# A change to a kernel

A Trainium2 kernel in raw Bass. Each change is traced through the code before it is run; then its result is given, and at the end why.

## The inputs

From the reference program:

~~~python
kernel_name = 'mk_decoder_preln_d2_seqx_r8_1fea44'
~~~

The reference program's inputs, by name, type and shape:

~~~text
x: float32 [4, 256, 256]
ctx_1024: float32 [4, 256, 128]
L0_attn_Wq: float32 [256, 256]
L0_attn_Wk: float32 [64, 256]
L0_attn_Wv: float32 [64, 256]
L0_attn_Wo: float32 [256, 256]
L0_xattn_in_proj_w: float32 [256, 128]
L0_xattn_conv_w: float32 [256, 1, 4]
L0_xattn_conv_b: float32 [256]
L0_xattn_x_proj_w: float32 [40, 256]
L0_xattn_dt_proj_w: float32 [256, 8]
L0_xattn_dt_proj_b: float32 [256]
L0_xattn_A_log: float32 [256, 16]
L0_xattn_D: float32 [256]
L0_ffn_gate_w: float32 [704, 256]
L0_ffn_up_w: float32 [704, 256]
L0_ffn_down_w: float32 [256, 704]
L0_ffn_gate_s: float32 [704]
L0_ffn_up_s: float32 [704]
L0_ffn_down_s: float32 [256]
L1_attn_w_qkv: float32 [3072, 256]
L1_attn_w_o: float32 [256, 2048]
L1_attn_qn_g: float32 [128]
L1_attn_qn_b: float32 [128]
L1_attn_kn_g: float32 [128]
L1_attn_kn_b: float32 [128]
L1_xattn_in_proj_w: float32 [256, 128]
L1_xattn_conv_w: float32 [256, 4]
L1_xattn_conv_b: float32 [256]
L1_xattn_x_proj_w: float32 [40, 256]
L1_xattn_dt_proj_w: float32 [256, 8]
L1_xattn_dt_proj_b: float32 [256]
L1_xattn_A_log: float32 [256, 16]
L1_xattn_D: float32 [256]
L1_ffn_Wr: float32 [32, 256]
L1_ffn_br: float32 [32]
L1_ffn_W1: float32 [32, 128, 256]
L1_ffn_W2: float32 [32, 256, 128]
L1_ffn_Ws1: float32 [256, 256]
L1_ffn_Ws2: float32 [256, 256]
~~~

## The kernel

This version passes the check below. Parts that the changes do not touch are left out, as marked.

~~~python
from contextlib import ExitStack
import concourse.bass as bass
import numpy as np
from concourse import mybir
F32 = mybir.dt.float32
BF16 = mybir.dt.bfloat16
F32R = mybir.dt.float32r
I32 = mybir.dt.int32
ALU = mybir.AluOpType
ACT = mybir.ActivationFunctionType
AX = mybir.AxisListType
P = 128
B, S, HID = 4, 256, 256
T = B * S
NT = T // P
# ... lines 16 to 27 left out
H1, KV1, D1 = 16, 4, 128
REP1 = H1 // KV1
NQ1, NK1 = H1 * D1, KV1 * D1
# ... lines 31 to 36 left out
WRING = 4
# ... lines 38 to 62 left out
    def wait(self, mark=None):
# ... lines 64 to 67 left out
def build(nc, io, out):
    ctx = ExitStack()
    with ctx:
# ... lines 71 to 74 left out
        X = sb("X", [P, NT, HID])
# ... lines 76 to 103 left out
        batch = lambda b: slice(S * b, S * b + S)
        pair = lambda pr: slice(HALF * pr, HALF * pr + HALF)
# ... lines 106 to 114 left out
        identb = sb("identb", [P, P], BF16)
        mask0 = sb("mask0", [P, W0 + P], BF16)
        mask1 = sb("mask1", [P, 3 * P], BF16)
        tabs = sb("tabs", [P, 6, 2, D1])
# ... lines 119 to 170 left out
        rope1 = ar(32, 8 * D1).rearrange("p (i h d) -> p i h d", i=4, h=2)
        gains = ar(36, 8 * D1).rearrange("p (i d) -> p i d", i=8)
        SQ = ar(0, 1024).rearrange("p (t n) -> p t n", t=2)
        JA = [ar(4 + 8 * s, 1024).rearrange("p (t n) -> p t n", t=2) for s in range(2)]
        JB = ar(8, 1024).rearrange("p (t n) -> p t n", t=2)
        KT = [ar(16 + 4 * s, 1024).rearrange("p (h q) -> p h q", h=KV1) for s in range(2)]
        QT = [ar(24 + 4 * s, 1024).rearrange("p (h q) -> p h q", h=REP1) for s in range(2)]
        V1 = [ar(32 + 4 * s, 1024).rearrange("p (t n) -> p t n", t=2) for s in range(2)]
        P1 = [ar(40 + 1.5 * s, 384) for s in range(2)]
        PT1 = [ar(43 + 1.5 * s, 384) for s in range(2)]
        aT1 = [ar(46 + s, 256) for s in range(2)]
        jst = sb("jst", [P, 2, 3, 8])
        nm1 = sb("nm1", [P, 2, 2])
        sum1 = sb("sum1", [P, 2, 2])
        rc1 = sb("rc1", [P, 2, 2])
# ... lines 186 to 192 stand in the diff
        MG = [ar(24 + 4 * s, T) for s in range(2)]
        MH = [ar(32 + 4 * s, T) for s in range(2)]
        gT = ar(40, T)[0:E, :]
        rET = ar(44, T)[0:E, :]
        at = [0]
        def router(*shape):
            n = int(np.prod(shape))
            at[0] += n
            z = arena[:, at[0] - n:at[0]]
            return z if len(shape) == 1 else z.rearrange("p (t n) -> p t n", t=shape[0])
        rS, rW, rGate = router(NT, E), router(NT, E), router(NT, E)
        rg = [router(NT * G) for i in range(6)]
# ... lines 205 to 208 left out
        ps = ctx.enter_context(nc.psum_tensor("ps", [P, 8, 512], F32))
        bc_dram = nc.dram_tensor("bc_dram", [2, DS, 2, HALF], F32, kind="Internal").ap()
        bcq_dram = nc.dram_tensor("bcq_dram", [B, DS, 2, S], F32, kind="Internal").ap()
        gate_dram = nc.dram_tensor("gate_dram", [E, T], F32, kind="Internal").ap()
        ld = {n: sem("ld_" + n) for n in ("ctx", "pk0", "pk1", "dtw0", "skip", "x", "ident", "masks", "rope0", "rope1", "wqkv0",
                                          "wo0", "ffn", "wdn", "wqkv1", "wo1", "shared", "route")}
        ld_bc = [sem(f"ld_bc{s}") for s in range(SB_LOADS)]
        ld_bq = ld_bc + [sem(f"ld_bq{s}") for s in range(SB_LOADS, QRING)]
        bq_base = [16 * LAYER_STEPS // SB_LOADS] * SB_LOADS + [0] * (QRING - SB_LOADS)
        bq_count = lambda q: bq_base[q % QRING] + 16 * (q // QRING + 1)
        ld_we = [sem(f"ld_we{s}") for s in range(WRING)]
        ld_gb = [sem(f"ld_gb{s}") for s in range(WRING)]
        names = """act_chain dve_chain pool_chain init lw_ready conv_mm conv_tanh u_half u_ready xdbl_mm xdbl_copied bc_stored0 bc_stored1
# ... lines 222 to 229 stand in the diff
        block = ctx.enter_context(nc.Block())
        bands = lambda a: a.rearrange("p (b s) -> p b s", b=B)
        xr = io["x"].rearrange("b (h p) d -> p (b h) d", p=P)
        outr = out.rearrange("b (h p) d -> p (b h) d", p=P)
        XN_ATT0, XN_GATE0, XN_FFN, XN_ATT1, XN_GATE1 = 2, 4, 6, 10, 12
        XN = {0: 0, 1: XN_ATT0, 2: XN_GATE0, 3: XN_FFN, 4: XN_ATT1, 5: XN_GATE1}
        TR_LNS = [0, 2, 3, 5]
        TR_BANK = [(4, 6), (0, 2), (0, 4), (0, 2)]
        CONV_BANK = [0, 4]
        DBU_BANK = 4
        ACC_BANK = 6
# ... lines 241 to 243 left out
        def _(sp):
            sp.dma_start(ctxp[:], io["ctxp"]).then_inc(ld["ctx"], 16)
            sp.dma_start(pk[0][:], io["pk0"]).then_inc(ld["pk0"], 16)
            sp.dma_start(X[:], xr).then_inc(ld["x"], 16)
# ... lines 248 to 253 left out
            sp.dma_start(identb[:], io["identb"]).then_inc(ld["masks"], 16)
            sp.dma_start(mask0[:], io["mask0"]).then_inc(ld["masks"], 16)
            sp.dma_start(mask1[:], io["mask1"]).then_inc(ld["masks"], 16)
# ... lines 257 to 291 left out
            sp.wait_ge(s["job_mm"], len(JOB))
            sp.wait_ge(s["v_mm"], B)
# ... lines 294 to 307 left out
            for hf in range(2):
                sp.wait_ge(s["x_new"], XN_GATE1 + 1 + hf)
                sp.dma_start(outr[:, 4 * hf:4 * hf + 4, :], X[:, 4 * hf:4 * hf + 4, :]).then_inc(s["out_done"], 16)
            sp.wait_ge(s["out_done"], 32)
        @block.gpsimd
        def _(pool):
# ... lines 314 to 321 left out
            def ln_rstd(L, halves=(0, 1)):
                for hf in halves:
                    z = slice(4 * hf, 4 * hf + 4)
                    pool.wait_ge(s["ln_mv"], NT * L + 4 * hf + 4)
                    ch.link(gp.tensor_scalar(lnve[:, z], lnmv[:, z, 1], 1e-5, None, ALU.add))
# ... lines 327 to 334 left out
            def zero_cols(l, slot):
                k = 3 if l else 0
                if slot == 0:
# ... lines 338 to 342 left out
                gp.memset(dA[slot][:].rearrange("p d (b s) -> p (d b) s", b=B)[:, :, 0:1], 0.0).then_inc(s["da_cols_zero"], 1)
# ... lines 344 to 361 left out
            for i in range(NI):
                m = mlen(i)
                gp.tensor_tensor(WDN[0:m, i, :], WDN[0:m, i, :], dsc[0:m, :], ALU.mult).then_inc(s["wdn_ready"], 1)
            pool.wait_ge(s["w1_mean"], 1)
            for c in range(HC):
                w = WB[:, c, 0:NQ1 + NK1].rearrange("p (h d) -> p h d", d=D1)
                gp.tensor_tensor(w, w, wmean[:, c, :].unsqueeze(2).broadcast_to([P, H1 + KV1, D1]), ALU.add).then_inc(s["w1_centered"], 1)
            zero_cols(1, 0)
            zero_cols(1, 1)
            for q in range(8):
                times_cq(q)
            ln_rstd(3, (0,))
            for q in range(8, Q_IN_FFN):
# ... lines 375 to 386 stand in the diff
            times_cq(QSTEPS - 1)
            ln_rstd(4)
            def w_low(x, src):
                slot = x % WRING
                gp.tensor_tensor(Wl[:, slot, :], src, Wh[:, slot, :].bitcast(F32), ALU.subtract).then_inc(s["w_lo"], 1)
            def hid_low(p):
                gp.tensor_tensor(MHl[:, p, :], MH[p], MHh[:, p, :].bitcast(F32), ALU.subtract).then_inc(s["m_lo"], 1)
            for x in range(2):
                pool.wait_ge(s["w_hi"], x + 1)
                w_low(x, WS[x])
            ln_rstd(5)
            pool.wait_ge(s["h_hi"], 2)
            z = slice(512, 1024)
# ... lines 400 to 419 left out
        def _(act):
# ... lines 421 to 467 left out
            def d_u(k):
# ... lines 469 to 471 left out
                for d in range(DT):
                    last = sc.mul(ACC[:, d, pair(pr)], U[:, d, pair(pr)], skip[:, l, d:d + 1])
                last.then_inc(s["skip_ready"], 1)
            def neg_a(l):
# ... lines 476 to 480 left out
                sc.mul(negA[:], negA[:], -1.0).then_inc(s["nega_ready"], 1)
# ... lines 482 to 522 left out
            softplus_ln(0)
            conv_tanh(1, 1)
            for d in range(DT):
                u_half(1, d)
            ln_tr_copy(0)
            step = iter(range(LAYER_STEPS))
            def steps_to(n):
                for k in step:
                    ssm_da(k)
                    if k == PAIR_STEPS + RING - 1:
                        y_copy(0)
                    if k >= n:
# ... lines 535 to 549 stand in the diff
            steps_to(7)
            act.wait_ge(s["rope0_done"], 1)
            for g in range(KV0):
                c = H0 * D0 + D0 * g
                sc.copy(K40[:, :, g, :].rearrange("p t (r d) -> p t r d", d=D0),
                        Q0[:, :, c:c + D0].unsqueeze(2).broadcast_to([P, NT, 4, D0])).then_inc(s["k4_ready"], 1)
            for g in range(KV0):
                c = NQK0 + D0 * g
                sc.copy(V0[:, :, (D0 + 1) * g:(D0 + 1) * g + D0], Q0[:, :, c:c + D0]).then_inc(s["v0_ready"], 1)
            for i in range(8):
                act.wait_ge(s["tr0_mm"], i + 1)
                g, part, hf = i // 4, (i // 2) % 2, i % 2
# ... lines 562 to 574 left out
            for u in range(UNITS0):
# ... lines 576 to 590 left out
                steps_to(AT0_AT[u] + 1)
            pv0_copy(UNITS0 - 1)
            steps_to(LAYER_STEPS - 1)
# ... lines 594 to 609 left out
            for j in range(2 * NI):
                m = mlen(j // 2)
                act.wait_ge(s["f_mm"], j + 1)
                act.wait_ge(s["fsc_ready"], 1)
                if j >= 2:
                    act.wait_ge(s["f_hid"], 2 * (j - 1))
                sc.activation(fth[j % 2][0:m, :], ps[0:m, 2 * (j % 2), :], ACT.Tanh,
                              scale=fsc[0:m, 2, j // 2:j // 2 + 1]).then_inc(s["f_tanh"], 1)
# ... lines 618 to 623 left out
                    softplus(3)
                if j == PREP_DT + 2:
                    softplus_ln(2)
                    softplus_ln(3)
                if j == PREP_DT + 5:
                    d_u(2)
                    d_u(3)
                if j in FFN_SSM_AT:
                    ssm_daq(next(step))
                    ssm_daq(next(step))
            for q in step:
                ssm_daq(q)
# ... lines 636 to 645 stand in the diff
                act.wait_ge(s["job_tr_mm"], 2 * j + x + 1)
                if i == 0 and b >= 2:
                    act.wait_ge(s["s1_mm"], H1 * (b - 1))
                if i > 0 and 4 * b + i - 1 >= 2:
                    act.wait_ge(s["s1_mm"], 4 * (4 * b + i - 2))
                sc.copy(dst[:, 2 * x:2 * x + 2, :].rearrange("p a b -> p (a b)"), ps[:, job_bank(j) + x, :]).then_inc(s["job_tr_copied"], 1)
            def v_copy(b):
                act.wait_ge(s["v_mm"], b + 1)
                if b >= 2:
                    act.wait_ge(s["pv1_mm"], H1 * (b - 1))
                k = v_bank(b)
                sc.copy(V1[b % 2], ps[:, k:k + 2, :]).then_inc(s["v_copied"], 1)
            def exp1(u):
                p = u % 2
                act.wait_ge(s["s1_max"], u + 1)
                if u >= 2:
                    act.wait_ge(s["pt1_mm"], u - 1)
                sc.activation(P1[p][:, 0:P], ps[:, 2 + p, 0:P], ACT.Exp, bias=nm1[:, p, 0:1],
# ... lines 664 to 669 stand in the diff
                    act.wait_ge(s["pv1_mm"], u - 1)
                sc.copy(PT1[u % 2], ps[:, 4, 0:3 * P]).then_inc(s["pt1_copied"], 1)
            def at_copy(u):
                act.wait_ge(s["pv1_mm"], u + 1)
                if u >= 2:
                    act.wait_ge(s["o1_mm"], u - 1)
                sc.copy(aT1[u % 2], ps[:, 4, 0:S]).then_inc(s["at1_copied"], 1)
            for kind, a in ATT1_PLAN:
                if kind == "vc":
                    v_copy(a)
                elif kind == "ln1":
                    ln_tr_copy(2, (1,))
                elif kind == "wo1":
                    act.wait_ge(s["fd_mm"], 4)
                    act.dma_start(WO1, io["wo1"]).then_inc(ld["wo1"], 16)
                elif kind == "sq":
                    job_sq(JOB[a])
                elif kind == "trc":
# ... lines 688 to 693 stand in the diff
                    at_copy(a)
                elif kind == "da":
                    ssm_daq(a[0], (a[1],))
                elif kind == "y":
                    yq_copy(a)
            gate_tanh(1)
            def w_high(x, src):
                sc.copy(Wh[:, x % WRING, :], src).then_inc(s["w_hi"], 1)
            act.wait_ge(ld["shared"], 32)
            for x in range(2):
                w_high(x, WS[x])
            for x in range(2, 4):
# ... lines 706 to 708 left out
            for hf in range(2):
                act.wait_ge(s["ln_tr_dve"], 6 + hf + 1)
                act.wait_ge(s["ln_tr_act"], 6 + hf + 1)
                z = slice(512 * hf, 512 * hf + 512)
# ... lines 713 to 718 left out
            sc.mul(BR, BR, -1.0).then_inc(s["r_bias"], 1)
# ... lines 720 to 722 left out
            for x in range(2):
# ... lines 724 to 726 left out
                sc.activation(MH[x], MR[x], ACT.Square).then_inc(s["m_sq"], 1)
# ... lines 728 to 752 left out
        def _(dve):
# ... lines 754 to 764 left out
            def u_half0(d):
                dve.wait_ge(s["conv_tanh"], d + 1)
                return ch.step(v.tensor_scalar(DU[:, d, pair(0)], ps[:, CONV_BANK[0] + d, :], pk[0][:, PK_CB + d:PK_CB + d + 1], 0.5,
                                               ALU.add, ALU.mult))
            def u_calc(k, d, mark=None):
# ... lines 770 to 775 left out
                v.scalar_tensor_tensor(U[:, d, pair(pr)], DEL[:, d, pair(pr)], 1.0, DU[:, d, pair(pr)], ALU.add,
                                       ALU.mult).then_inc(s["u_ready"], 1)
            def delta_max0():
                for d in range(DT):
                    dve.wait_ge(s["sp_abs"], d + 1)
                    ch.step(v.tensor_scalar(DEL[:, d, pair(0)], ps[:, CONV_BANK[0] + d, :], pk[0][:, PK_DB + d:PK_DB + d + 1], 0.0,
                                            ALU.add, ALU.max))
            def delta_round(k):
# ... lines 784 to 786 left out
                if k == 0:
                    ch.link(v.tensor_scalar(one, e, 1.0, None, ALU.add))
# ... lines 789 to 792 left out
                ch.link(v.scalar_tensor_tensor(flat(one), flat(one), -1.0, flat(e), ALU.add, ALU.subtract))
                ch.step(v.tensor_tensor(DEL[:, :, pair(pr)], DEL[:, :, pair(pr)], one, ALU.subtract))
            def delta_sum(k):
# ... lines 796 to 798 left out
                v.tensor_tensor(DEL[:, :, pair(pr)], DEL[:, :, pair(pr)], temps(k)[2], ALU.add).then_inc(s["delta_ready"], 1)
# ... lines 800 to 817 left out
            def ssm_scan(g):
# ... lines 819 to 822 left out
                v.tensor_tensor_scan(f(h), f(a), f(dbu(g)), 0.0, ALU.mult, ALU.add).then_inc(s["scan_done"], 1)
# ... lines 824 to 830 left out
            def ssm_step(g):
                ssm_dbu(g)
                ssm_scan(g)
# ... lines 834 to 842 left out
            def scanq(q):
# ... lines 844 to 847 left out
                v.tensor_tensor_scan(f(qring(hS, q)), f(qring(dA, q)), ps[:, DBQ_BANK, :], 0.0, ALU.mult,
                                     ALU.add).then_inc(s["scan_done"], 1)
# ... lines 850 to 854 left out
            def ln_stats(L, hf):
                tiles = range(4 * hf, 4 * hf + 4)
                for t in tiles:
                    if L == 0:
                        dve.wait_ge(ld["x"], 16)
                    elif L == 4:
# ... lines 861 to 863 left out
                    ch.step(v.bn_stats(lnst[:, t, :], X[:, t, :]))
# ... lines 865 to 868 left out
            def ln_apply(L, hf):
                dve.wait_ge(s["ln_rstd"], 2 * L + hf + 1)
                for t in range(4 * hf, 4 * hf + 4):
                    v.tensor_scalar(H[:, t, :], X[:, t, :], lnmv[:, t, 0:1], lnrs[:, t:t + 1], ALU.subtract,
# ... lines 873 to 876 left out
            def residual(bank0, ready, count, hf):
                dve.wait_ge(s[ready], count)
                x = X[:, 4 * hf:4 * hf + 4, :].rearrange("p t d -> p (t d)")
                v.tensor_tensor(x, x, ps[:, bank0 + 2 * hf:bank0 + 2 * hf + 2, :].rearrange("p a b -> p (a b)"),
                                ALU.add).then_inc(s["x_new"], 1)
            def fd_residual(hf):
                dve.wait_ge(s["fd_mm"], 2 * hf + 2)
                x = X[:, 4 * hf:4 * hf + 4, :].rearrange("p t d -> p (t d)")
                k = FD_BANK[hf]
                v.tensor_tensor(x, x, ps[:, k:k + 2, :].rearrange("p a b -> p (a b)"), ALU.add).then_inc(s["x_new"], 1)
# ... lines 887 to 895 left out
            delta_round(0)
            delta_sum(0)
            delta_u(0)
            ssm_dbu(0)
            for hf in both:
                ln_tr_copy(0, hf)
            for d in range(DT):
                u_calc(1, d)
            ssm_scan(0)
            ssm_step(1)
            ssm_step(2)
# ... lines 907 to 912 stand in the diff
            for hf in range(2):
                for x in range(2):
                    pick = lambda a, y: tb0(a)[:, :, hf, :].rearrange("p b (n d) -> p b n d", d=D0)[:, :, :, 16 * y:16 * y + 16]
                    sn = sin0[:, hf, :].rearrange("p (n d) -> p n d", d=D0)[:, :, 16 * x:16 * x + 16]
                    v.tensor_tensor(pick(RB, x), pick(QK0, 1 - x), sn.unsqueeze(1).broadcast_to([P, B, H0 + KV0, 16]),
                                    ALU.mult).then_inc(s["rope0_sin"], 1)
            dve.wait_ge(s["rope0_sin"], 4)
            dve.wait_ge(s["rope0_cos"], 1)
            v.tensor_tensor(QK0, RA, RB, ALU.add).then_inc(s["rope0_add"], 1)
            dve.wait_ge(s["rope0_add"], 1)
            ch.link(v.tensor_reduce(st0[:, 0, :], QKV0, AX.X, ALU.add))
# ... lines 924 to 941 stand in the diff
            v.tensor_tensor(QKV0, QKV0, heads0(st0[:, 2, :]), ALU.mult).then_inc(s["rope0_done"], 1)
            def at0(u):
                b, g, rp = unit0(u)
                dve.wait_ge(s["pv0_tr"], u + 1)
                if u:
                    dve.wait_ge(s["at0_ready"], u)
                o = ps[:, 3, 0:S].rearrange("p (h d) -> p h d", d=2 * D0)
                v.reciprocal(rden0[:], o[:, :, D0 - g]).then_inc(s["at0_den"], 1)
                dve.wait_ge(s["at0_den"], u + 1)
                c = P * g + 2 * D0 * rp
                v.tensor_tensor(H[:, 2 * b:2 * b + 2, c:c + 2 * D0].rearrange("p t (r d) -> p t r d", d=D0),
# ... lines 953 to 958 left out
            for g in range(6, LAYER_STEPS - 4):
                ssm_step(g)
# ... lines 961 to 966 left out
            ssm_step(LAYER_STEPS - 4)
            a_tr_copy(1)
            ssm_step(LAYER_STEPS - 3)
# ... lines 970 to 972 left out
            ssm_step(LAYER_STEPS - 2)
            for hf in both:
                ln_apply(1, hf)
            ssm_step(LAYER_STEPS - 1)
            def gate(l):
                for hf in both:
                    dve.wait_ge(s["gate_tanh"], 2 * l + hf + 1)
                    flat = H[:, 4 * hf:4 * hf + 4, :].rearrange("p a b -> p (a b)")
                    v.scalar_tensor_tensor(flat, hT[:, hf, :], 1.0, flat, ALU.add, ALU.mult).then_inc(s["gate_h"], 1)
                for hf in both:
                    dve.wait_ge(s["gate_mm"], 2 * l + hf + 1)
                    h, x = H[:, 4 * hf:4 * hf + 4, :], X[:, 4 * hf:4 * hf + 4, :]
# ... lines 985 to 996 left out
                    v.tensor_tensor(x, x, h, ALU.add).then_inc(s["x_new"], 1)
# ... lines 998 to 1009 left out
            def w1_means():
                dve.wait_ge(ld["wqkv1"], 16)
                for c in range(HC):
                    ch.step(v.tensor_reduce(wmean[:, c, :], WB[:, c, 0:NQ1 + NK1].rearrange("p (h d) -> p h d", d=D1), AX.X, ALU.add))
                ch.wait()
                v.tensor_scalar(wmean[:], wmean[:], -1.0 / D1, None, ALU.mult).then_inc(s["w1_mean"], 1)
            def tables():
                dve.wait_ge(ld["rope1"], 32)
                for x in range(2):
                    row = lambda i: gains[:, 4 * x + i, :].unsqueeze(1).broadcast_to([P, 2, D1])
# ... lines 1020 to 1025 left out
                    last = v.tensor_tensor(t(2), t(2), sn, ALU.add)
# ... lines 1027 to 1029 left out
            for j in range(2 * NI):
                m, i, hf = mlen(j // 2), j // 2, j % 2
                dve.wait_ge(s["fsc_ready"], 1)
                dve.wait_ge(s["f_tanh"], j + 1)
                v.scalar_tensor_tensor(ft1[j % 2][0:m, :], fth[j % 2][0:m, :], 1.0, ps[0:m, 2 * (j % 2), :], ALU.add,
                                       ALU.mult).then_inc(s["f_hid"], 1)
                dve.wait_ge(s["f_hid"], 2 * j + 1)
                v.scalar_tensor_tensor(hid0[0:m, i, 512 * hf:512 * hf + 512], ps[0:m, 2 * (j % 2) + 1, :], fsc[0:m, 1, i:i + 1],
                                       ft1[j % 2][0:m, :], ALU.mult, ALU.mult).then_inc(s["f_hid"], 1)
# ... lines 1039 to 1053 left out
            fd_residual(0)
            ln_stats(3, 0)
            quarters(step, 2)
            ln_apply(3, 0)
            tables()
            fd_residual(1)
            ln_stats(3, 1)
            ln_tr_copy(2, 0)
            ln_apply(3, 1)
            def job(b, i):
                j, x = JOB[b, i], 0 if i else 1
                k = job_bank(j)
# ... lines 1066 to 1072 stand in the diff
                v.tensor_tensor(h4(job_a(j)), pj, bc(tabs[:, 3 * x, :, :]), ALU.mult).then_inc(s["job_rot"], 1)
                if j >= 2:
                    dve.wait_ge(s["job_add"], j)
# ... lines 1076 to 1087 stand in the diff
                v.tensor_tensor(job_a(j), job_a(j), job_b(j), ALU.add).then_inc(s["job_add"], 1)
                dve.wait_ge(s["job_add"], j + 1)
                dve.wait_ge(s["job_rstd"], j + 1)
                for t in range(2):
                    for h in range(REP1):
                        c = slice(D1 * h, D1 * h + D1)
                        v.scalar_tensor_tensor(job_a(j)[:, t, c], job_a(j)[:, t, c], jst[:, j % 2, 2, REP1 * t + h:REP1 * t + h + 1],
                                               tabs[:, 3 * x + 2, t, :], ALU.mult, ALU.add).then_inc(s["job_rope"], 1)
            def max1(u):
                p = u % 2
                dve.wait_ge(s["s1_mm"], u + 1)
                if u >= 2:
                    dve.wait_ge(s["s1_exp"], 2 * (u - 1))
                ch.step(v.tensor_reduce(nm1[:, p, 0:1], ps[:, 2 + p, 0:P], AX.X, ALU.max, negate=True))
                v.tensor_reduce(nm1[:, p, 1:2], ps[:, 2 + p, P:3 * P], AX.X, ALU.max, negate=True).then_inc(s["s1_max"], 1)
# ... lines 1103 to 1119 stand in the diff
                    max1(a)
                elif kind == "norm":
                    norm1(a)
                elif kind == "dbu":
                    dbq(a)
                elif kind == "scan":
                    scanq(a)
                elif kind == "res":
                    dve.wait_ge(s["o1_mm"], H1 * (a + 1))
                    x = X[:, 2 * a:2 * a + 2, :].rearrange("p t d -> p (t d)")
                    v.tensor_tensor(x, x, ps[:, 5, :], ALU.add).then_inc(s["x_new"], 1)
            for hf in both:
# ... lines 1132 to 1139 left out
            z = slice(0, 512)
# ... lines 1141 to 1145 left out
            v.tensor_scalar(rS, ps[:, 6, 0:NT * E].rearrange("p (t e) -> p t e", t=NT), 1.0, None, ALU.add).then_inc(s["r_sum"], 1)
# ... lines 1147 to 1158 left out
            ch.link(v.tensor_tensor(rGW[:, :, 0:G], rg[4].rearrange("p (t g) -> p t g", g=G),
                                    rg[1].rearrange("p (t g) -> p t g", g=G), ALU.add))
# ... lines 1161 to 1180 left out
            ch.link(v.tensor_reduce(rsum[:, 0, :], rW, AX.X, ALU.add))
            ch.link(v.tensor_scalar(rsum[:, 0, :], rsum[:, 0, :], 1e-20, None, ALU.add))
# ... lines 1183 to 1198 left out
        def _(pe):
            mm, tr = nc.tensor.matmul, nc.tensor.transpose
            def conv(k, tiles=range(DT)):
# ... lines 1202 to 1206 left out
                for d in tiles:
                    for c in range(DC):
                        last = mm(ps[:, CONV_BANK[l] + 2 * pr + d, :], LW[l][:, c, P * d:P * d + P], ctxp[:, 2 * pr:2 * pr + 2, c:c + S],
                                  start=(c == 0), stop=(c == DC - 1))
                    last.then_inc(s["conv_mm"], 1)
            def add_tr(src, first, final):
                for j in range(4):
                    for d in range(DT):
                        last = mm(ps[:, ACC_BANK + j // 2, 256 * (j % 2) + P * d:256 * (j % 2) + P * d + P], src[:, d, P * j:P * j + P], ident[:],
                                  start=(first and j % 2 == 0 and d == 0), stop=final, is_transpose=True, skip_group_check=True)
# ... lines 1217 to 1226 left out
            def add_trq(src, first, final):
                for j in range(2):
                    for d in range(DT):
                        last = mm(ps[:, YQ_BANK, S * j + P * d:S * j + P * d + P], src[:, d, P * j:P * j + P], ident[:],
                                  start=(first and j == 0 and d == 0), stop=final, is_transpose=True, skip_group_check=True)
# ... lines 1232 to 1241 left out
            def xdbl(k):
# ... lines 1243 to 1245 left out
                for d in range(DT):
                    last = mm(ps[0:DR + 2 * DS, CONV_BANK[l] + 2 * pr, :], xp[:, d, :], U[:, d, pair(pr)], start=(d == 0), stop=(d == DT - 1))
                last.then_inc(s["xdbl_mm"], 1)
            def dtpre(k):
# ... lines 1250 to 1253 left out
                for d in range(DT):
                    last = mm(ps[:, CONV_BANK[l] + 2 * pr + d, :], dtw[l][:, P * d:P * d + P], temps(k)[3][0:DR, :], start=True, stop=True)
# ... lines 1256 to 1277 left out
            for t in range(NT):
# ... lines 1279 to 1281 left out
                for c in range(HC):
                    last = mm(ps[:, 4 + t % 4, 0:NQKV0], hT[:, c, P * t:P * t + P], WQKV0[:, c, :], start=(c == 0), stop=(c == HC - 1))
# ... lines 1284 to 1303 left out
            def s0(u):
# ... lines 1305 to 1310 left out
                rows = lambda i: slice(D0 * (2 * rp + i), D0 * (2 * rp + i) + D0)
                for i in range(2):
                    mm(ps[:, bank(i), 0:W0 + P], identb[:], mask0[:], start=True, stop=True, skip_group_check=True)
                for i in range(2):
                    mm(ps[:, bank(i), 0:W0], kT0[rows(i), g, q0:q0 + P], qT0[rows(i), g, q0:q0 + W0], start=False, stop=True,
                       skip_group_check=True)
                for i in range(2):
                    last = mm(ps[:, bank(i), W0:W0 + P], kT0[rows(i), g, q0 + P:q0 + S], qT0[rows(i), g, q0 + P:q0 + S], start=False,
                              stop=True, skip_group_check=True)
                last.then_inc(s["s0_mm"], 1)
            def pv0(u):
# ... lines 1322 to 1326 left out
                for kb_ in range(2):
                    for r in range(2):
                        last = mm(ps[2 * D0 * r:2 * D0 * r + 2 * D0, 2, 0:S], V0[:, 2 * b + kb_, g:g + 2 * D0], PT0[u % 2][:, r, kb_, :],
# ... lines 1330 to 1363 left out
            def o0(hf):
                pe.wait_ge(s["a_tr_act"], hf + 1)
                pe.wait_ge(s["a_tr_dve"], hf + 1)
                for t in range(4 * hf, 4 * hf + 4):
                    for g in range(KV0):
                        last = mm(ps[:, t // 2, 256 * (t % 2):256 * (t % 2) + 256], aT0[:, g, P * t:P * t + P], WO0[:, g, :],
# ... lines 1370 to 1393 left out
            for j in range(2 * NI):
                m, i, hf = mlen(j // 2), j // 2, j % 2
                ln_ready(1, min(j, 1))
                if j >= 2:
                    pe.wait_ge(s["f_hid"], 2 * (j - 1))
                for x in range(2):
                    for c in range(HC):
                        last = mm(ps[0:m, 2 * (j % 2) + x, :], WGU[:, c, INTER * x + P * i:INTER * x + P * i + m],
                                  hT[:, c, 512 * hf:512 * hf + 512], start=(c == 0), stop=(c == HC - 1))
                last.then_inc(s["f_mm"], 1)
# ... lines 1404 to 1413 left out
            pe.wait_ge(s["f_hid"], 4 * NI)
            pe.wait_ge(s["wdn_ready"], NI)
            def fd(hf):
                for t in range(4 * hf, 4 * hf + 4):
                    for i in range(NI):
                        m = mlen(i)
                        last = mm(ps[:, FD_BANK[hf] + (t % 4) // 2, 256 * (t % 2):256 * (t % 2) + 256], hid0[0:m, i, P * t:P * t + P], WDN[0:m, i, :],
                                  start=(i == 0), stop=(i == NI - 1))
                    if t % 2 == 1:
                        last.then_inc(s["fd_mm"], 1)
# ... lines 1424 to 1431 left out
            pe.wait_ge(s["w1_centered"], HC)
            def project(b, c0, bank):
                if b == B // 2:
                    ln_ready(2, 1)
                for t in range(2):
                    for c in range(HC):
                        last = mm(ps[:, bank + t, :], hT[:, c, P * (2 * b + t):P * (2 * b + t) + P], WB[:, c, c0:c0 + 512],
                                  start=(c == 0), stop=(c == HC - 1))
                return last
            def banks_free(kind, a):
# ... lines 1442 to 1444 left out
                if was == "proj":
                    pe.wait_ge(s["job_sq"], JOB[b] + 1)
                    pe.wait_ge(s["job_rot"], 3 * (JOB[b] + 1))
                elif was == "tr":
                    pe.wait_ge(s["job_tr_copied"], 2 * JOB[b[:2]] + 2)
                else:
                    pe.wait_ge(s["v_copied"], b + 1)
            def v_job(b):
# ... lines 1453 to 1455 left out
                project(b, NQ1 + NK1, v_bank(b)).then_inc(s["v_mm"], 1)
            def rope_job(b, i):
                j = JOB[b, i]
# ... lines 1459 to 1461 left out
                project(b, NQ1 if i == 0 else NK1 * (i - 1), job_bank(j)).then_inc(s["job_mm"], 1)
            def job_tr(b, i, x):
                j = JOB[b, i]
                pe.wait_ge(s["job_rope"], 8 * (j + 1))
                if x == 0:
                    banks_free("tr", (b, i, 0))
                for h in range(2):
                    for t in range(2):
                        last = tr(ps[:, job_bank(j) + x, S * h + P * t:S * h + P * t + P], job_a(j)[:, t, D1 * (2 * x + h):D1 * (2 * x + h) + D1], ident[:])
                last.then_inc(s["job_tr_mm"], 1)
            def s1(u):
                b, h = u // H1, u % H1
                g, p = h // REP1, u % 2
                pe.wait_ge(s["job_tr_copied"], 2 * max(JOB[b, 0], JOB[b, 1 + g]) + 2)
# ... lines 1476 to 1486 stand in the diff
                    pe.wait_ge(s["v_copied"], 1)
                for x in range(3):
                    last = tr(ps[:, 4, P * x:P * x + P], P1[u % 2][:, P * x:P * x + P], ident[:])
                last.then_inc(s["pt1_mm"], 1)
            def pv1(u):
                b, h = u // H1, u % H1
                g = h // REP1
                pe.wait_ge(s["pt1_copied"], u + 1)
                pe.wait_ge(s["v_copied"], b + 1)
                va = V1[b % 2]
                mm(ps[:, 4, 0:S], va[:, 0, D1 * g:D1 * g + D1], PT1[u % 2][:, 0:S], start=True, stop=True, skip_group_check=True)
                mm(ps[:, 4, P:S], va[:, 1, D1 * g:D1 * g + D1], PT1[u % 2][:, S:3 * P], start=False, stop=True,
                   skip_group_check=True).then_inc(s["pv1_mm"], 1)
            def o1(u):
                b, h = u // H1, u % H1
                pe.wait_ge(s["at1_copied"], u + 1)
                if u == 0:
                    pe.wait_ge(ld["wo1"], 16)
                if h == 0 and b:
                    pe.wait_ge(s["x_new"], XN_FFN + b)
                for t in range(2):
                    last = mm(ps[:, 5, 256 * t:256 * t + 256], aT1[u % 2][:, P * t:P * t + P], WO1[:, h, :], start=(h == 0 and t == 0),
                              stop=(h == H1 - 1), skip_group_check=True)
                last.then_inc(s["o1_mm"], 1)
            for kind, a in ATT1_PLAN:
                if kind == "v":
                    v_job(a)
                elif kind == "ln1":
                    ln_tr(2, (1,))
                elif kind == "proj":
                    rope_job(*a)
                elif kind == "tr":
                    job_tr(*a)
                elif kind == "acc":
                    accq(a)
                elif kind == "s":
                    s1(a)
                elif kind == "pt":
                    pt1(a)
                elif kind == "pv":
                    pv1(a)
                elif kind == "o":
# ... lines 1529 to 1532 left out
            for hf in range(2):
                ln_ready(3, hf)
                for c in range(HC):
                    last = mm(ps[0:E, 4 + hf, :], WRT[:, c, :], hT[:, c, 512 * hf:512 * hf + 512], start=(c == 0), stop=(c == HC - 1))
            last.then_inc(s["r_mm"], 1)
            def in_parts(out, wh, wl, xh, xl, start, stop, **kw):
                mm(out, wh, xh, start=start, stop=False, **kw)
                mm(out, wh, xl, start=False, stop=False, **kw)
                return mm(out, wl, xh, start=False, stop=stop, **kw)
            def w1(p, slot):
                for hf in range(2):
                    z = slice(512 * hf, 512 * hf + 512)
                    for c in range(HC):
                        m = slice(M * c, M * c + M)
                        last = in_parts(ps[:, 2 * p + hf, :], Wh[:, slot, m], Wl[:, slot, m], hTh[:, c, z], hTl[:, c, z],
                                        start=(c == 0), stop=(c == HC - 1))
                last.then_inc(s["m_mm"], 1)
            def w2(p, slot, first=False, final=False):
                w = slice(HC * M, HC * M + HID)
                for t in range(NT):
                    z = slice(P * t, P * t + P)
                    last = in_parts(ps[:, 4 + t // 2, 256 * (t % 2):256 * (t % 2) + 256], MHh[:, p, z], MHl[:, p, z],
                                    Wh[:, slot, w], Wl[:, slot, w], start=(first and t % 2 == 0), stop=final, skip_group_check=True)
# ... lines 1556 to 1598 left out
AT0_AT = [12 + u for u in range(UNITS0)]
A_TR_UNIT = UNITS0 // 2
def unit0(u):
    return u // (2 * KV0), (u // 2) % KV0, u % 2
FFN_SSM_AT = [9, 11]
PREP_XDBL, PREP_DT = 1, 3
def att1_plan():
    units = B * H1
    parts = {}
    def at(slot, *p):
        parts.setdefault(slot, []).append(p)
    def rope_job(slot, b, i, rope=3, tr=5):
# ... lines 1611 to 1617 stand in the diff
            at(slot + tr, "trc", (b, i, x))
    def v_job(slot, b):
        at(slot, "v", b)
        at(slot, "vc", b)
    rope_job(-8, 0, 0, 2, 3)
    rope_job(-7, 0, 1, 2, 3)
    at(-7, "wo1", 0)
    at(-6, "ln1", 0)
    v_job(-5, 0)
    for b in range(B):
        u = H1 * b
        rope_job(u - 3, b, 2)
        rope_job(u, b, 3)
        rope_job(u + 3, b, 4)
        if b + 1 < B:
# ... lines 1633 to 1639 stand in the diff
            ssm += [("da", (m + 3, d)) for d in range(DT)]
        ssm.append(("step", m))
    price = lambda p: cost.get(p[0], 0)
    pe = {"proj": 3.4, "v": 3.4, "tr": 0.45}
    load = [3 + sum(pe.get(p[0], 0) for p in parts.get(u, [])) for u in range(units)]
    total = sum(price(p) for u in range(units) for p in parts.get(u, [])) + sum(price(p) for p in ssm)
    plan = []
    behind = []
    spent = 0.0
    ok = lambda q: 0 <= q < units
    for u in range(min(parts), units + 4):
        mine = parts.get(u, [])
        pick = lambda *kinds: [p for kind in kinds for p in mine if p[0] == kind]
        if ok(u - 4) and (u - 4) % H1 == H1 - 1:
            plan.append(("res", (u - 4) // H1))
        if ok(u + 1) or u == -1:
            plan.append(("s", u + 1))
        plan += pick("tr", "trc")
        if ok(u - 1):
            plan += [("norm", u - 1)]
        if ok(u - 2):
            plan.append(("pv", u - 2))
        if ok(u - 2):
            plan.append(("at", u - 2))
        if ok(u):
            plan += [("max", u), ("exp", u)]
        if ok(u - 3):
            plan.append(("o", u - 3))
        plan += pick("ln1", "v", "proj") + behind
        behind = []
        now = []
        if ok(u):
            spent += sum(price(p) for p in mine)
            while ssm and spent + price(ssm[0]) / 2 < total * sum(load[:u + 1]) / sum(load):
                spent += price(ssm[0])
                now.append(ssm.pop(0))
# ... lines 1676 to 1682 stand in the diff
                done = [m - 1] if m > Q_IN_FFN else []
                if m == QSTEPS - 1:
                    done.append(m)
                for q in done:
                    behind.append(("acc", q))
                    if q % DS == DS - 1:
                        behind.append(("y", q // DS))
    return plan + behind
ATT1_PLAN = att1_plan()
JOB = {a: j for j, a in enumerate(a for kind, a in ATT1_PLAN if kind == "proj")}
def bank_order():
    claims = [p for p in ATT1_PLAN if p[0] in ("proj", "v") or (p[0] == "tr" and p[1][2] == 0)]
    claims = [p for p in claims if p != ("v", 0) and (p[0] == "v" or p[1][:2] != (0, 1))]
    before = {}
    for one, two in zip(claims, claims[1:]):
        before[two] = one
    return before
BEFORE = bank_order()
_ORDER = ["x", "ctxp", "pk0", "pk1", "dtw0", "dtw1", "ident", "identb", "mask0", "mask1", "cos0", "sin0", "rope1", "gains",
          "wqkv0", "wo0", "ffn", "wdn", "skip", "fsc", "dsc", "wqkv1", "wo1", "we", "wrt", "br"]
def _layout(i):
# ... lines 1704 to 1728 left out
    sc = np.zeros((2, NI * P), f)
# ... lines 1730 to 1733 left out
    o["wo1"] = wt(a["L1_attn_w_o"])
# ... lines 1735 to 1741 left out
    sw = lambda z: np.concatenate([z[D1 // 2:], z[:D1 // 2]])
    o["gains"] = np.stack([rows(z) for z in (g[0], g[1], sw(g[0]), sw(g[1]), g[2], g[3], sw(g[2]), sw(g[3]))], 1)
    o["ident"] = np.eye(P, dtype=f)
    o["identb"] = np.eye(P).astype(bf16)
# ... lines 1746 to 1749 left out
    o["mask1"] = np.concatenate([tri, np.zeros((P, P)), tri], 1).astype(bf16)
    def rope(dim):
# ... lines 1752 to 1756 left out
    cs, sn = rope(D0)
    o["cos0"], o["sin0"] = half(np.tile(cs, (1, H0 + KV0))), half(np.tile(sn, (1, H0 + KV0)))
    cs, sn = rope(D1)
    qs = f(D1 ** -0.5)
# ... lines 1761 to 1772 left out
~~~

## The check

Each version is built for the chip and then run in the instruction-level simulator with its race detector on. The run must end, and the outputs must be finite and agree with the reference within bounds. A version can fail by a data race, a semaphore race, a deadlock, NaN or inf, wrong values, a read of memory that it has not written, or a refusal by the build. The simulator fills memory that was never written with NaN and refuses most reads of bytes that still belong to an earlier tile. The race detector takes semaphore waits and drains, with what follows from them, as order. Queue order serves between TensorE's matmuls and transposes, except in the row-tile case below; on another engine it does not order a compute instruction's write after an earlier compute instruction's read, whatever the distance. It also counts as data races, when nothing orders them, two engines on one PSUM bank and 32-partition quadrant, reads included; two matmuls from different row tiles of one tiling mode into one bank and quadrant; and two Pool instructions in which different Q7 cores both read or both write the same 16 partitions, the cores being counted from each operand's start partition. A wait on an engine's compute instruction covers its earlier compute instructions. Most reads of SBUF or PSUM bytes last written under another tensor's name are refused, padding included.

## Change 1, to the kernel above

~~~diff
--- before.py
+++ after.py
@@ -186,7 +186,6 @@
         job_bank = lambda j: 2 if j == 1 else 0
         job_a = lambda j: JA[j % 2]
         job_b = lambda j: V1[1] if j == 1 else JB
-        job_s = lambda j: (QT[1].rearrange("p h q -> p (h q)").rearrange("p (t n) -> p t n", t=2)) if j == 1 else SQ
         v_bank = lambda b: 0 if b else 4
         GB = [ar(4 * s, T) for s in range(WRING)]
         MR = [ar(16 + 4 * s, T) for s in range(2)]
@@ -222,8 +221,8 @@
             dtpre_mm sp_abs sp_max sp_exp sp_one sp_ln delta_ready du_ready skip_ready da_cols_zero da_ready dbu_ready scan_done c_ready acc_mm y_out
             ln_mv ln_rstd ln_h ln_tr_mm ln_tr_act ln_tr_dve qkv0_mm qkv0_copied rope0_cos rope0_sin rope0_add rope0_mean rope0_rot rope0_sq rope0_rs rope0_done v0_ready k4_ready tr0_mm tr0_copied
             s0_mm s0_tanh s0_exp pv0_mm pv0_copied pv0_tr at0_den at0_ready a_tr_mm a_tr_act a_tr_dve o0_mm x_new fsc_ready gate_tanh gate_h gate_mm gate_t nega_exp nega_ready pt0_fill
-            f_mm f_tanh f_hid fd_mm wdn_ready w1_mean w1_centered job_mm job_sq job_rot job_sum job_rstd job_add job_rope
-            job_tr_mm job_tr_copied v_mm v_copied s1_mm s1_max s1_exp s1_rc s1_norm pt1_mm pt1_copied pv1_mm at1_copied o1_mm
+            f_mm f_tanh f_hid fd_mm wdn_ready w1_mean w1_centered job_mm job_sq job_rot job_rstd job_add job_rope
+            job_tr_mm job_tr_copied v_mm v_copied s1_mm s1_max s1_exp s1_rc s1_norm s1_first pt1_mm pt1_copied pv1_mm at1_copied o1_mm
             r_bias r_mm r_exp r_tr r_sum r_gate gt_mm gt_copied gate_stored h_hi h_lo_dve h_lo_pool w_hi w_lo
             m_mm m_relu m_sq m_gated m_hid m_hi m_lo m_out m_last out_done""".split()
         s = {n: sem(n) for n in names}
@@ -375,12 +374,14 @@
                 times_cq(q)
             ln_rstd(3, (1,))
             def job(j):
-                pool.wait_ge(s["job_sum"], j + 1)
+                pool.wait_ge(s["job_sq"], j + 1)
+                if j >= 2:
+                    pool.wait_ge(s["job_rope"], 8 * (j - 1))
                 st = jst[:, j % 2]
                 ch.link(gp.tensor_scalar(st[:, 1, :], st[:, 0, :], 1.0 / D1, 1e-5, ALU.mult, ALU.add))
                 gp.tensor_tensor(st[:, 2, :], st[:, 1, :], mhalf[:], ALU.pow).then_inc(s["job_rstd"], 1)
             for kind, a in ATT1_PLAN:
-                if kind == "sum":
+                if kind == "sq":
                     job(JOB[a])
                 elif kind == "dbu" and a > Q_IN_FFN:
                     times_cq(a - 1)
@@ -535,15 +536,13 @@
                         break
             steps_to(0)
             d_u(0)
+            steps_to(3)
             xdbl_copy(1)
-            steps_to(1)
             softplus(1)
             softplus_ln(1)
-            steps_to(2)
             for t in range(NT):
                 act.wait_ge(s["qkv0_mm"], t + 1)
                 sc.copy(Q0[:, t, :], ps[:, 4 + t % 4, 0:NQKV0]).then_inc(s["qkv0_copied"], 1)
-            steps_to(3)
             d_u(1)
             act.wait_ge(s["rope0_rot"], 1)
             sc.activation(SQ0, Q0.rearrange("p t n -> p (t n)"), ACT.Square).then_inc(s["rope0_sq"], 1)
@@ -636,10 +635,14 @@
             ln_tr_copy(2, (0,))
             def job_sq(j):
                 act.wait_ge(s["job_mm"], j + 1)
-                if j:
-                    act.wait_ge(s["job_sum"], j)
+                if j >= 2:
+                    act.wait_ge(s["job_rstd"], j - 1)
                 k = job_bank(j)
-                sc.activation(job_s(j), ps[:, k:k + 2, :], ACT.Square).then_inc(s["job_sq"], 1)
+                for t in range(2):
+                    for h in range(REP1):
+                        c = slice(D1 * h, D1 * h + D1)
+                        last = sc.activation(SQ[:, t, c], ps[:, k + t, c], ACT.Square, accum_out=jst[:, j % 2, 0, REP1 * t + h:REP1 * t + h + 1])
+                last.then_inc(s["job_sq"], 1)
             def job_copy(b, i, x):
                 j = JOB[b, i]
                 dst = KT[b % 2] if i == 0 else QT[(4 * b + i - 1) % 2]
@@ -664,6 +667,10 @@
                               accum_out=sum1[:, p, 0:1]).then_inc(s["s1_exp"], 1)
                 sc.activation(P1[p][:, P:3 * P], ps[:, 2 + p, P:3 * P], ACT.Exp, bias=nm1[:, p, 1:2],
                               accum_out=sum1[:, p, 1:2]).then_inc(s["s1_exp"], 1)
+            def norm_first(u):
+                p = u % 2
+                act.wait_ge(s["s1_rc"], u + 1)
+                sc.mul(P1[p][:, 0:P], P1[p][:, 0:P], rc1[:, p, 0:1]).then_inc(s["s1_first"], 1)
             def pt_copy(u):
                 act.wait_ge(s["pt1_mm"], u + 1)
                 if u >= 2:
@@ -688,6 +695,8 @@
                     job_copy(*a)
                 elif kind == "exp":
                     exp1(a)
+                elif kind == "norm":
+                    norm_first(a)
                 elif kind == "ptc":
                     pt_copy(a)
                 elif kind == "at":
@@ -907,6 +916,7 @@
             delta_round(1)
             delta_sum(1)
             delta_u(1)
+            ssm_step(3)
             dve.wait_ge(s["qkv0_copied"], NT)
             dve.wait_ge(ld["rope0"], 32)
             v.tensor_tensor(tb0(RA), tb0(QK0), cos0.unsqueeze(1).broadcast_to([P, B, 2, NQK0]), ALU.mult).then_inc(s["rope0_cos"], 1)
@@ -924,18 +934,18 @@
             v.tensor_scalar(st0[:, 0, :], st0[:, 0, :], 1.0 / D0, None, ALU.mult).then_inc(s["rope0_mean"], 1)
             dve.wait_ge(s["rope0_mean"], 1)
             v.tensor_tensor(QKV0, QKV0, heads0(st0[:, 0, :]), ALU.subtract).then_inc(s["rope0_rot"], 1)
-            for g in range(3, 6):
+            for g in range(4, 6):
                 ssm_step(g)
             dve.wait_ge(s["rope0_sq"], 1)
             ch.link(v.tensor_reduce(st0[:, 1, :], SQ0.rearrange("p (n d) -> p n d", d=D0), AX.X, ALU.add))
             ch.link(v.tensor_scalar(st0[:, 1, :], st0[:, 1, :], 1.0 / D0, 1e-6, ALU.mult, ALU.add))
             ch.link(v.tensor_single_scalar(st0[:, 2, :].bitcast(I32), st0[:, 1, :].bitcast(I32), 1, ALU.arith_shift_right))
             ch.link(v.tensor_scalar(st0[:, 2, :].bitcast(I32), st0[:, 2, :].bitcast(I32), -1.0, float(0x5F3759DF), ALU.mult, ALU.add))
-            for k in range(4):
+            for k in range(3):
                 ch.link(v.tensor_tensor(st0[:, 3, :], st0[:, 2, :], st0[:, 2, :], ALU.mult))
                 ch.link(v.scalar_tensor_tensor(st0[:, 3, :], st0[:, 3, :], -0.5, st0[:, 1, :], ALU.mult, ALU.mult))
                 last = v.scalar_tensor_tensor(st0[:, 2, :], st0[:, 3, :], 1.5, st0[:, 2, :], ALU.add, ALU.mult)
-                if k < 3:
+                if k < 2:
                     ch.link(last)
             last.then_inc(s["rope0_rs"], 1)
             dve.wait_ge(s["rope0_rs"], 1)
@@ -1066,7 +1076,7 @@
                 pj = ps[:, k:k + 2, :].rearrange("p t (h d) -> p t h d", d=D1)
                 bc = lambda a: a.unsqueeze(2).broadcast_to([P, 2, REP1, a.shape[-1]])
                 h4 = lambda a: a.rearrange("p t (h d) -> p t h d", d=D1)
-                dve.wait_ge(s["job_sq"], j + 1)
+                dve.wait_ge(s["job_mm"], j + 1)
                 if j >= 2:
                     dve.wait_ge(s["job_tr_mm"], 2 * (j - 1))
                 hd = D1 // 2
@@ -1076,12 +1086,6 @@
                 for y in range(2):
                     v.tensor_tensor(h4(job_b(j))[:, :, :, hd * y:hd * y + hd], pj[:, :, :, hd * (1 - y):hd * (1 - y) + hd],
                                     bc(tabs[:, 3 * x + 1, :, hd * y:hd * y + hd]), ALU.mult).then_inc(s["job_rot"], 1)
-            def job_sum(b, i):
-                j = JOB[b, i]
-                if j >= 2:
-                    dve.wait_ge(s["job_rope"], 8 * (j - 1))
-                dve.wait_ge(s["job_sq"], j + 1)
-                v.tensor_reduce(jst[:, j % 2, 0, :], job_s(j).rearrange("p t (h d) -> p (t h) d", d=D1), AX.X, ALU.add).then_inc(s["job_sum"], 1)
             def job_rope(b, i):
                 j, x = JOB[b, i], 0 if i else 1
                 dve.wait_ge(s["job_rot"], 3 * (j + 1))
@@ -1103,17 +1107,16 @@
             def norm1(u):
                 p = u % 2
                 dve.wait_ge(s["s1_exp"], 2 * (u + 1))
+                if u >= 2:
+                    dve.wait_ge(s["s1_first"], u - 1)
                 v.reciprocal(rc1[:, p, :], sum1[:, p, :]).then_inc(s["s1_rc"], 1)
                 dve.wait_ge(s["s1_rc"], u + 1)
-                v.tensor_scalar(P1[p][:, 0:P], P1[p][:, 0:P], rc1[:, p, 0:1], None, ALU.mult).then_inc(s["s1_norm"], 1)
                 v.tensor_scalar(P1[p][:, P:3 * P], P1[p][:, P:3 * P], rc1[:, p, 1:2], None, ALU.mult).then_inc(s["s1_norm"], 1)
             for kind, a in ATT1_PLAN:
                 if kind == "rot":
                     job(*a)
                 elif kind == "ln1":
                     ln_tr_copy(2, 1)
-                elif kind == "sum":
-                    job_sum(*a)
                 elif kind == "rope":
                     job_rope(*a)
                 elif kind == "max":
@@ -1476,11 +1479,13 @@
                 if u >= 2:
                     pe.wait_ge(s["s1_exp"], 2 * (u - 1))
                 q, k = QT[(4 * b + g) % 2], KT[b % 2]
-                mm(ps[:, 2 + p, 0:3 * P], identb[:], mask1[:], start=True, stop=True, skip_group_check=True)
+                diagonal = lambda z: z.rearrange("p (k n) -> p k n", k=3)[:, 0::2, :]
+                mm(diagonal(ps[:, 2 + p, 0:3 * P]), identb[:], diagonal(mask1[:]), start=True, stop=True, skip_group_check=True)
                 mm(ps[:, 2 + p, 0:P], q[:, h % REP1, 0:P], k[:, g, 0:P], start=False, stop=True, skip_group_check=True)
                 mm(ps[:, 2 + p, P:3 * P], q[:, h % REP1, P:S], k[:, g, :], start=False, stop=True, skip_group_check=True).then_inc(s["s1_mm"], 1)
             def pt1(u):
-                pe.wait_ge(s["s1_norm"], 2 * (u + 1))
+                pe.wait_ge(s["s1_norm"], u + 1)
+                pe.wait_ge(s["s1_first"], u + 1)
                 if u:
                     pe.wait_ge(s["at1_copied"], u)
                 else:
@@ -1611,7 +1616,6 @@
         at(slot, "proj", (b, i))
         at(slot, "sq", (b, i))
         at(slot + 1, "rot", (b, i))
-        at(slot + 1, "sum", (b, i))
         at(slot + rope, "rope", (b, i))
         for x in range(2):
             at(slot + tr, "tr", (b, i, x))
@@ -1633,7 +1637,7 @@
             rope_job(u + 6, b + 1, 0)
             rope_job(u + 9, b + 1, 1, 3, 4)
             v_job(u + 12, b + 1)
-    cost = {"rot": 2.6, "sum": 1.2, "rope": 3.2, "step": 2.0}
+    cost = {"rot": 2.6, "rope": 3.2, "step": 2.0}
     ssm = [("da", (m, d)) for m in range(Q_IN_FFN, Q_IN_FFN + 3) for d in range(DT)]
     for m in range(Q_IN_FFN, QSTEPS):
         if m + 3 < QSTEPS:
@@ -1676,7 +1680,7 @@
         plan += [p for p in now if p[0] == "da"] + pick("vc", "sq")
         if ok(u - 1):
             plan += [("pt", u - 1), ("ptc", u - 1)]
-        plan += pick("wo1", "rope", "rot", "sum")
+        plan += pick("wo1", "rope", "rot")
         for kind, m in now:
             if kind == "step":
                 plan += [("dbu", m), ("scan", m)]
~~~

### Trace

1. The hunks, in the diff's order.
 - `job_s` removed (QT[1] or SQ as square buffer).
 - Semaphore `job_sum` removed, `s1_first` added.
 - Pool `job`: waits `job_sq` and, for j >= 2, `job_rope`; dispatched on "sq".
 - ACT early steps: `steps_to(3)` moved before `xdbl_copy(1)`.
 - ACT `job_sq`: eight Square activations into SQ with `accum_out` in `jst[:, j % 2, 0, .]`; reads PSUM banks k, k+1; waits `job_rstd`.
 - ACT `norm_first`: scales P1[p][:, 0:P] by rc1, raises `s1_first`.
 - ACT dispatch: "norm" added.
 - DVE: `ssm_step(3)` moved before the `qkv0_copied` wait; the range becomes 4..5.
 - DVE rsqrt iterations: 4 to 3.
 - DVE `job`: first wait changes from `job_sq` to `job_mm`.
 - DVE `job_sum` removed.
 - DVE `norm1`: first-half scaling removed, `s1_first` wait added.
 - PE `s1`: mask matmul covers only the two outer 128-column blocks of bank 2+p.
 - PE `pt1`: waits `s1_norm` u+1 and `s1_first` u+1.
 - Plan: the "sum" entries and their cost are removed.

2. `job_sum` removal. Its increment was in DVE `job_sum`; its waiters were Pool `job` and ACT `job_sq`. Both waits are replaced, and the plan no longer emits "sum". No printed wait is left on it.

3. Pool `job` and the jst ring. For j=0 ACT fills `jst[:, 0, 0, 0:8]` and `last.then_inc(s["job_sq"], 1)` follows the eighth activation; a wait on a compute instruction covers its engine's earlier compute instructions. Pool waits `job_sq` 1, reads row 0, writes rows 1 and 2, raises `job_rstd` to 1. For j=2 ACT waits `job_rstd` 1, so Pool's read of row 0 for job 0 is over before the overwrite. Pool then waits `job_rope` 8*(2-1)=8, so DVE's reads of row 2 for job 0 are over. The last job, j=19 with five jobs for each of four batches, waits `job_rstd` 18 and `job_rope` 144; both belong to job 17, the same slot. The ring closes.

4. Operands of the new Square. Output SQ is SBUF, [128,128] per instruction; input is 128 columns of one bank; `accum_out` is a [128,1] fp32 place. exp1 already gives `accum_out` on ACT in the same form. Each accumulator place is distinct: 4*t+h is 0 to 7. Squares of job j overwrite SQ from job j-1 on the same engine; after the change no printed line reads SQ. Legality closes.

5. ACT step order. `steps_to(0)` consumes step 0; `steps_to(3)` consumes 1, 2, 3 before `xdbl_copy(1)`. Could da(3) wait on a scan that needs `xdbl_copy(1)`? On DVE, `ssm_scan(0)`, `ssm_step(1)` and `ssm_step(2)` stand before `delta_round(1)`, so scans 0 to 2 do not need the second pair. The body of `ssm_da` and RING are left out. A ring of at least 2 would ask da(3) for scan 2 at the latest, which is reachable. No printed line forms a cycle.

6. DVE `ssm_step(3)` now precedes the wait for `qkv0_copied` = NT. It needs da(3), issued on ACT before the copies. The lines feeding dbu are left out, and bank use there (DBU_BANK 4 against the qkv0 banks 4 to 7) cannot be settled. Nothing printed shows a fault.

7. Three Newton steps. The loop runs k=0,1,2; linking is done for k=0,1, and the last increments `rope0_rs`. A bit-trick start has error about 3.4e-2; steps give about 1.7e-3, 4e-6, then fp32 rounding. Accuracy closes.

8. DVE `job` and ACT `job_sq` on the projection banks. PE ends `rope_job` with `.then_inc(s["job_mm"], 1)`. ACT: `act.wait_ge(s["job_mm"], j + 1)`, then reads `ps[:, k + t, c]`. DVE: `dve.wait_ge(s["job_mm"], j + 1)`, then `v.tensor_tensor(h4(job_a(j)), pj, ...)` with `pj = ps[:, k:k + 2, :]`, and two further reads of `pj` for the sine half. For j=0, k=0: both engines read banks 0 and 1 on all 128 partitions, four quadrants each. Is anything left to order them?
 - ACT side: j=0 has no second wait, since `if j >= 2` skips it.
 - DVE side: j=0 skips `job_tr_mm` and `job_add`. The plan places proj and sq of (0,0) in slot -8 and rot in slot -7; DVE has no branch for "sq" and no earlier plan item that waits on ACT's square. "ln1" comes in slot -6, after it.
 - In the old code `dve.wait_ge(s["job_sq"], j + 1)` held DVE back until ACT had left the banks. That line is gone.
 So after job_mm = 1 both reads are free to overlap.

9. The same pair on later trips. j=1 uses banks 2 and 3, again with only `job_mm` 2 on both sides for this pair. At j=2 ACT waits `job_rstd` 1, which covers Pool's job 0 and not DVE's rot of job 2; DVE waits `job_tr_mm` 2 and `job_add` 2, which concern the earlier jobs. At j=19 ACT waits `job_rstd` 18 and DVE waits `job_tr_mm` 36 and `job_add` 19; neither names the other's access to job 19's banks. Rope waits `job_rstd` j+1 only after rot has already read. The pair is unordered throughout. The Trainium skill's PSUM page says that two engines on one bank and quadrant collide with reads against reads included, ScalarE against VectorE by name, and that the hardware does not arbitrate. The check counts the same as a data race.

10. Reuse of those banks by PE. `banks_free` waits `job_sq` JOB+1 and `job_rot` 3*(JOB+1), so both readers are covered before a later overwrite. That side closes and does not help step 9.

11. `norm_first`. ACT waits `s1_rc` u+1, which DVE raises after `s1_exp` 2*(u+1); P1[p][:, 0:P] is then written. DVE scales columns P:3P only, so the halves are disjoint. `norm1(2)` waits `s1_first` 1 before rewriting rc1 slot 0, which unit 0's ACT scaling read. exp1(2) waits `pt1_mm` 1, which follows `s1_first` 1 through PE. In the plan, norm(u-1) on ACT comes after exp(u-1), so `s1_rc` is reachable. PE's `pt1(0)` waits `s1_norm` 1 and `s1_first` 1; the last, u=63, waits 64 of each, and 64 are raised. These close.

12. The mask matmul. `rearrange("p (k n)", k=3)[:, 0::2, :]` takes columns 0:128 and 256:384, 256 columns both in output and moving operand. With start=True it clears the written bits of the whole bank on its four quadrants, which the Trainium skill's PSUM page states as the zero region. The middle columns 128:256 have clear bits, so the third matmul, start=False, overwrites there and adds at 256:384. mask1's middle block is `np.zeros((P, P))`, so the value is the same. No stale data remains.

13. Weighing. Ring counts, the split normalisation, the mask and the iteration count hold as printed. The hidden lines around the early steps leave a small doubt about a stall. What is certain on the printed lines is step 8: from the first projection job on, ACT's Square and DVE's rotation read the same two PSUM banks with no order between them. The forecast is a data race, as a PSUM bank conflict in banks 0 and 1 at job 0.

Verdict before the run: it fails with a data race (chance of passing: 4 in 100).

### Result

The version failed with a data race.

~~~text
PsumBankConflict: PSUM bank conflict (core 0): Activation READ(ps) and the earlier DVE READ(ps) both use PSUM bank 0, partitions 0-31, and nothing orders them: the earlier instruction is DVE instruction #336 and engine Activation is only synchronized with DVE instructions through #329.
Prior Instruction I-3873 : DVE TensorTensor out=[dt.float32@arena_set+2112:[[12288, 128], [128, 8], [1, 64]]] in=[dt.float32@ps_set:[[4096, 128], [128, 8], [1, 64]], dt.float32@tabs_set+1088:[[1536, 128], [128, 2], [0, 4], [1, 64]]] op=AluOpType.mult  update:S[job_rot]++1
Current Instruction I-1567 : ACT Activation wait:S[job_mm]>=1 out=[dt.float32@arena_set:[[12288, 128], [1, 128]], dt.float32@jst_set:[[48, 128], [1, 1]]] in=[dt.float32@ps_set:[[4096, 128], [1, 128]], 0, 1, 0] func=ActivationFunctionType.Square 
~~~

## Trying a fix

Steps 8 and 9 found this: Activation I-1567 is the Square of job 0, waiting only for `job_mm` 1, and DVE I-3873 is its sine-half read of bank 0. DVE's `job_mm` wait set it off; waiting for `job_sq` restores the order for every job and both banks.

~~~diff
--- before.py
+++ after.py
@@ -1077,5 +1077,5 @@
                 bc = lambda a: a.unsqueeze(2).broadcast_to([P, 2, REP1, a.shape[-1]])
                 h4 = lambda a: a.rearrange("p t (h d) -> p t h d", d=D1)
-                dve.wait_ge(s["job_mm"], j + 1)
+                dve.wait_ge(s["job_sq"], j + 1)
                 if j >= 2:
                     dve.wait_ge(s["job_tr_mm"], 2 * (j - 1))
~~~

The count j + 1 is raised by the eighth Square, so DVE reads the pair of banks only after ACT has left them, and `job_mm` follows through ACT. The plan puts every "sq" before its "rot", and job_sq(j) waits only on Pool's job j - 2, so no cycle appears. The split normalisation and the partial mask have likely not yet run to the end; their counts close on the printed lines, which leaves a modest risk. Chance of passing: 88 in 100.

The patched version failed with a data race.

~~~text
RaceCondition: Single-core race (core 0)
WRITE(arena) without proper synchronization with prior op WRITE(arena) which is Activation instruction #252, but this WRITE is only synchronized with Activation instructions through #251.
Prior Instruction I-1567 : ACT Activation wait:S[job_mm]>=1 out=[dt.float32@arena_set:[[12288, 128], [1, 128]], dt.float32@jst_set:[[48, 128], [1, 1]]] in=[dt.float32@ps_set:[[4096, 128], [1, 128]], 0, 1, 0] func=ActivationFunctionType.Square 
Current Instruction I-1576 : ACT Activation wait:S[job_mm]>=2 out=[dt.float32@arena_set:[[12288, 128], [1, 128]], dt.float32@jst_set+24:[[48, 128], [1, 1]]] in=[dt.float32@ps_set+1024:[[4096, 128], [1, 128]], 0, 1, 0] func=ActivationFunctionType.Square 
~~~

### A second try, on top of the first

The bank conflict of the first message is gone, so its cause was right; it hid another fault. Now I-1576, the first Square of job 1 (`job_mm` 2, jst offset 24, bank 2), overwrites `SQ[:, 0, 0:128]` at arena offset 0, which I-1567 of job 0 wrote as Activation instruction #252; ACT has waited only through #251. The change gave every job the one SQ, dropped the separate `job_s` of job 1 and replaced the `job_sum` j wait by `job_rstd` j - 1 from j = 2 on. That count ends at job j - 2, so job j - 1's Squares are uncovered at every j >= 1, not at job 1 alone. Queue order does not serve on ACT. A repair can wait for `job_sq` j; a second buffer would need arena space that the printed lines do not show free.

~~~diff
--- before.py
+++ after.py
@@ -638,4 +638,6 @@
                 if j >= 2:
                     act.wait_ge(s["job_rstd"], j - 1)
+                if j:
+                    act.wait_ge(s["job_sq"], j)
                 k = job_bank(j)
                 for t in range(2):
~~~

`job_sq` reaches j with the eighth Square of job j - 1, already issued by ACT, so the wait cannot deadlock; it covers that job's earlier Squares too. The eight within a job write disjoint columns, and `job_rstd` still guards jst. ACT's rewrite of P1 follows exp1 through `s1_rc`, and the next exp1 of that slot follows it through `pt1_mm`. The remaining risk is a reuse of these bytes in left-out lines or a fault in the later, still unrun part. Chance of passing: 87 in 100.

The patched version passed the check.

The run confirms both waits under the check; the patched version was not run on a chip. The bank conflict is cured, giving up the overlap of one job's Square and rotation.

- "uncovered at every j >= 1": the printed plan covers job j - 1 from j = 2, through "trc" or `s1_max`.
- "space that the printed lines do not show free": the removed `job_s` gave job 1 `QT[1]`; restoring it is another possible mend, which was not run.
- "waits only on Pool's job j - 2": `job_mm` too.

## Why change 1 failed

The deciding rule for the first fault is in the check and in the Trainium skill's PSUM page: two engines may not use one bank and quadrant at once, reads included. Before the change, DVE `job` waited for `job_sq` j + 1, so the squares were done first. That page measured ScalarE read against VectorE read raising the error on trn2, with wrong data, so a chip would be harmed whenever the reads overlap.

The second fault rests on the check's rule that only waits and drains order one ACT write after another. The separate buffer of job 1 and the `job_sum` wait had protected it. No printed line reads `SQ` after the change, so that overwrite by itself alters no printed result, and the second wait answers the check rather than a wrong value in the printed lines.

The trace in hindsight. Step 8 decided the first fault, with the right pair, banks and missing wait. Step 4 closed the overwrite of `SQ` by the next job because it is on the same engine; the second run shows that the check does not accept this at job 1, and the patched version adds a wait there. Recounted: `job_rope` 8*18 = 144, `job_tr_mm` 2*18 = 36 and `job_add` 19 at j = 19 hold. Step 9's "unordered throughout" is borne out by the run at job 0 only: the step weighed the waits in the two functions, not every interleaved plan item, and the first run stopped at job 0. Step 5 guessed at the left-out `ssm_da` and RING; under its assumption a ring of 2 points at scan 3 - 2 = 1, inside its bound. Step 6 also rested on left-out lines. The patched version keeps those reorderings, the three Newton steps, the split normalisation and the narrower mask, so these doubts are settled for the check, not for the chip.

To carry over. When a change lets a second engine start from the producer's semaphore instead of the first reader's, check whether both read the same PSUM bank and quadrant: two reads there also need an order. When it also merges two buffers into one, check that a wait or a drain covers the earlier write, even on the same engine; between compute instructions queue order serves the check only among TensorE's matmuls and transposes, except for two matmuls from different row tiles of one tiling mode into one bank and quadrant.
